# A change to a kernel

A Trainium2 kernel in raw Bass. Each change is traced through the code before it is run; then its result is given, and at the end why.

## The inputs

From the reference program:

~~~python
kernel_name = 'mk_seq_postln_d1_jaxref_r8_cc7ee3'
~~~

The reference program's inputs, by name, type and shape:

~~~text
L0_attn_x: float32 [4, 1024, 128]
L0_attn_Wq: float32 [128, 128]
L0_attn_bq: float32 [128]
L0_attn_Wk: float32 [128, 128]
L0_attn_bk: float32 [128]
L0_attn_Wv: float32 [128, 128]
L0_attn_bv: float32 [128]
L0_attn_Wo: float32 [128, 128]
L0_attn_bo: float32 [128]
L0_attn_phase_modulators: float32 [16, 16]
L0_attn_interference_weights: float32 [16]
L0_ffn_router_w: float32 [128, 9]
L0_ffn_router_b: float32 [9]
L0_ffn_w1: float32 [8, 128, 512]
L0_ffn_w2: float32 [8, 512, 128]
~~~

## The kernel

This version passes the check below. Parts that the changes do not touch are left out, as marked.

~~~python
from contextlib import ExitStack
import numpy as np
import concourse.bass as bass
from concourse import mybir
FP32 = mybir.dt.float32
I32 = mybir.dt.int32
ALU = mybir.AluOpType
ACT = mybir.ActivationFunctionType
AX = mybir.AxisListType
P = 128
B, S, E = 4, 1024, 128
H, D, W = 16, 8, 16
NE, F, NR = 8, 512, 9
KT = S // P
HALF = 512
NH = B * H
VC = 32
G = 4
QG = S // G
NCH = 2 * W
CK = KT // 2
SLOTS = 4
GT = 4
NG = B * S // (GT * P)
FC = F // P
TAIL = KT // GT
PAIRS = NH // 2
FIRST_PAIR = H // 2
SCALE = 1.0 / np.sqrt(D)
KERR = 2.7e-18 * 1000000.0
EPS = 1e-5
SAFE_SCORE = 9000.0
SAFE_PRODUCT = SAFE_SCORE / (SCALE * D)
MAGIC = 1.5 * 2.0 ** 23
TWO_PI = (6.28125, 0.0019352436065673828, 6.357301884918343e-08)
PI = 3.1415925
RSQRT_SEED = float(0x5F3759DF)
START = 1
SP_FULLS, SP_FREES = KT + 2, KT + 1
def build(nc, x, wq, bq, wk, bk, wv, bv, wo, bo, pm, iw, rw, rb, w1, w2, out):
    qt_dram = nc.dram_tensor("qt_scratch", (B, P, S), FP32, kind="Internal").ap()
    kt_dram = nc.dram_tensor("kt_scratch", (B, P, S), FP32, kind="Internal").ap()
    v_dram = nc.dram_tensor("v_scratch", (B, P, KT, E), FP32, kind="Internal").ap()
    att_dram = nc.dram_tensor("att_scratch", (B * S // P, P, E), FP32, kind="Internal").ap()
# ... lines 45 to 47 left out
    with ctx:
        def sb(name, shape, dt=FP32):
            return ctx.enter_context(nc.sbuf_tensor(name, shape, dt))
        def ps(name, shape):
            return ctx.enter_context(nc.psum_tensor(name, shape, FP32))
        def sem(name):
            return ctx.enter_context(nc.semaphore(name))
        ident = sb("ident", [P, P])
# ... lines 56 to 58 left out
        pm_sb = sb("pm_sb", [P, W * H])
        trig = sb("trig", [P, W * H])
        wl_weight = sb("wl_weight", [P, W])
        wq_sb, wk_sb, wv_sb, wo_sb = (sb(n, [P, E]) for n in ("wq_sb", "wk_sb", "wv_sb", "wo_sb"))
        bq_sb, bk_sb = sb("bq_sb", [P, 1]), sb("bk_sb", [P, 1])
        bv_sb, bo_sb = sb("bv_sb", [P, E]), sb("bo_sb", [P, E])
        rw_sb, rb_sb = sb("rw_sb", [P, NR]), sb("rb_sb", [P, NR])
        peak = sb("peak", [P, 2 * B])
# ... lines 67 to 74 left out
        ring = sb("ring", [P, SLOTS, CK * S])
        vh = sb("vh", [P, KT, VC])
        colmax = sb("colmax", [P, S])
        rowmax = sb("rowmax", [P, KT])
        numer = sb("numer", [P, 2, HALF])
        recip = sb("recip", [P, 4, 8])
        coef = sb("coef", [P, 4, 8])
        parts = sb("parts", [P, W, 8, D])
        att = sb("att", [P, KT, E])
        tile_w = sb("tile_w", [P, NE * F])
        tile_h = sb("tile_h", [P, NE * F])
        tile_x, tile_att, tile_attT, tile_z, tile_x1, tile_x1T, tile_out = (
            sb(n, [P, E]) for n in ("tile_x", "tile_att", "tile_attT", "tile_z", "tile_x1", "tile_x1T", "tile_out"))
        tile_small = sb("tile_small", [P, 96])
        pv = ps("pv", [P, 2, HALF])
        tr = ps("tr", [P, 2, HALF])
        sc = ps("sc", [P, 2, S])
        consts_loaded = sem("consts_loaded")
# ... lines 93 to 96 left out
        def apart(engine):
            engine.nop(nofuse=True)
# ... lines 99 to 104 left out
        peak_made = sem("peak_made")
        qkv_stored = sem("qkv_stored")
        peak_rows, peak_step = sem("peak_rows"), sem("peak_step")
        xa = scores[:, 0, 0, :].rearrange("p (t e) -> p t e", e=E)
        xT = scores[:, 0, 1, :]
        CONST_DMAS = 12
        def sync_setup(sp):
            def everywhere(ap, n):
                return ap.rearrange("(o n) -> o n", o=1).to_broadcast([P, n])
# ... lines 114 to 150 left out
        def scalar_setup(act):
            act.wait_ge(scale_step, 5)
            nc.scalar.activation(trig[:, :], trig[:, :], ACT.Sin, scale=0.5).then_inc(sine_ready, 1)
            act.wait_ge(consts_loaded, 16 * CONST_DMAS)
            act.preload_act_table(ACT.Exp)
            with act.Fori(0, B) as b:
                act.wait_ge(q_mm, b + 1)
                act.wait_ge(qkv_stored, 48 * b + START)
                act.wait_ge(peak_made, b + START)
                nc.scalar.activation(qt[:, :], sc[:, 1, :], ACT.Identity, bias=bq_sb[:, 0:1]).then_inc(q_made, 1)
                act.wait_ge(k_mm, b + 1)
                nc.scalar.activation(kt_[:, :], sc[:, 0, :], ACT.Identity, bias=bk_sb[:, 0:1]).then_inc(k_made, 1)
        def tensor_setup(pe):
            pe.wait_ge(consts_made, 1)
            pe.wait_ge(consts_loaded, 16 * CONST_DMAS)
            with pe.Fori(0, B) as b:
# ... lines 167 to 185 left out
                last.then_inc(v_mm, 1)
            pe.wait_ge(peak_step, 1)
            for i in range(2):
                last = nc.tensor.matmul(pv[0:1, 0, i * P:(i + 1) * P], peak[:, i:i + 1], ident[:, :],
                                        start=True, stop=True)
            last.then_inc(peak_rows, 1)
        def vector_setup(dve):
            dve.wait_ge(consts_loaded, 16 * CONST_DMAS)
            whole = colmax[:, 0:W * H]
            nc.vector.tensor_scalar(wl_weight[:, :], wl_weight[:, :], 1.0 / W, None, ALU.mult)
            nc.vector.tensor_scalar(whole, pm_sb[:, :], 1.0 / (2.0 * np.pi), MAGIC, ALU.mult, ALU.add).then_inc(scale_step, 1)
            dve.wait_ge(scale_step, 1)
            nc.vector.tensor_scalar(whole, whole, MAGIC, None, ALU.subtract).then_inc(scale_step, 1)
            src = pm_sb[:, :]
            for i, part in enumerate(TWO_PI):
                dve.wait_ge(scale_step, 2 + i)
                nc.vector.scalar_tensor_tensor(trig[:, :], whole, -part, src, ALU.mult, ALU.add).then_inc(scale_step, 1)
                src = trig[:, :]
            dve.wait_ge(sine_ready, 1)
            nc.vector.tensor_tensor(pm_sb[:, :], trig[:, :], trig[:, :], ALU.mult).then_inc(scale_step, 1)
            dve.wait_ge(scale_step, 6)
            nc.vector.tensor_scalar(trig[:, :], pm_sb[:, :], -2.0, 1.0, ALU.mult, ALU.add).then_inc(scale_step, 1)
            dve.wait_ge(scale_step, 7)
            nc.vector.tensor_tensor(pm_sb[:, :], trig[:, :], trig[:, :], ALU.mult).then_inc(scale_step, 1)
            dve.wait_ge(scale_step, 8)
            nc.vector.tensor_scalar(scales[:, :], pm_sb[:, :], SCALE, None, ALU.mult).then_inc(scale_step, 1)
            with dve.Fori(0, B) as b:
                dve.wait_ge(xT_ready, b + 1 + START)
                dve.wait_ge(v_mm, b + START)
                nc.vector.tensor_copy(xT, sc[:, 0, :]).then_inc(xT_made, 1)
                dve.wait_ge(v_mm, b + 1 + START)
                dve.wait_ge(qkv_stored, 48 * b + START)
                nc.vector.tensor_tensor(vv[:, :, :], tr[:, :, :].rearrange("p a (t e) -> p (a t) e", e=E),
                                        bv_sb[:, :].rearrange("p (o e) -> p o e", o=1).to_broadcast([P, KT, E]),
                                        ALU.add).then_inc(v_made, 1)
                dve.wait_ge(q_made, b + 1 + START)
                nc.vector.tensor_reduce(peak[:, bass.ds(b, 1)], qt[:, :], axis=AX.X, op=ALU.max,
                                        apply_absolute_value=True)
                dve.wait_ge(k_made, b + 1 + START)
                nc.vector.tensor_reduce(peak[:, bass.ds(b + B, 1)], kt_[:, :], axis=AX.X, op=ALU.max,
                                        apply_absolute_value=True).then_inc(peak_made, 1)
            dve.wait_ge(peak_made, B + START)
            nc.vector.tensor_reduce(recip[:, 0, 0:2], peak[:, :].rearrange("p (i b) -> p i b", b=B), axis=AX.X, op=ALU.max).then_inc(peak_made, 1)
            dve.wait_ge(peak_made, B + 1 + START)
            nc.vector.tensor_copy(peak[:, 0:2], recip[:, 0, 0:2]).then_inc(peak_step, 1)
            dve.wait_ge(peak_rows, 1)
            nc.vector.tensor_reduce(peak_row[:, :], pv[0:1, 0, 0:2 * P].rearrange("p (i q) -> p i q", q=P), axis=AX.X,
                                    op=ALU.max).then_inc(peak_step, 1)
            dve.wait_ge(peak_step, 2)
            nc.vector.tensor_tensor(product[:, :], peak_row[:, 0:1], peak_row[:, 1:2], ALU.mult).then_inc(peak_step, 1)
            dve.wait_ge(peak_step, 3)
            nc.vector.tensor_scalar(flag[:, :], product[:, :], SAFE_PRODUCT, None, ALU.is_lt).then_inc(flag_ready, 1)
        def stepper(dve, signal, base, counted):
            def then(ins):
                ins.then_inc(signal, 1)
                counted[0] += 1
                dve.wait_ge(signal, base + counted[0])
            return then
        def over_tiles(row, nt):
            n = row.shape[1]
            return row[:, :].rearrange("p (o n) -> p o n", o=1).to_broadcast([P, nt, n])
        def wide(a, nt):
            return a.rearrange("p (t o) -> p t o", o=1).to_broadcast([P, nt, NR])
        def norm_views(a, nt):
            cols = [a[:, i * nt:(i + 1) * nt] for i in range(8, 11)]
            return (a[:, 0:6 * nt].rearrange("p (t s) -> p t s", s=6), a[:, 6 * nt:8 * nt].rearrange("p (t s) -> p t s", s=2), *cols)
        def route_views(a, nt):
            return [a[:, i * NR * nt:(i + 1) * NR * nt].rearrange("p (t r) -> p t r", r=NR) for i in range(7)]
        def layer_norm(then, src, dst, nt, views, dve):
            stats, mv, var_, y_, t_ = views
            src, dst = (a.rearrange("p (t e) -> p t e", e=E) for a in (src, dst))
            for t in range(nt):
                last = nc.vector.bn_stats(stats[:, t, :], src[:, t, :])
            then(last)
            apart(dve)
            for t in range(nt):
                last = nc.vector.bn_aggr(mv[:, t, :], stats[:, t, :])
            then(last)
            then(nc.vector.tensor_scalar(var_, mv[:, :, 1], EPS, None, ALU.add))
            then(nc.vector.tensor_scalar(y_.bitcast(I32), var_.bitcast(I32), -0.5, RSQRT_SEED, ALU.mult, ALU.add))
            for _ in range(4):
                then(nc.vector.tensor_tensor(t_, y_, y_, ALU.mult))
                then(nc.vector.scalar_tensor_tensor(t_, t_, -0.5, var_, ALU.mult, ALU.mult))
                then(nc.vector.scalar_tensor_tensor(y_, t_, 1.5, y_, ALU.add, ALU.mult))
            for t in range(nt):
                last = nc.vector.tensor_scalar(dst[:, t, :], src[:, t, :], mv[:, t, 0:1], y_[:, t:t + 1], ALU.subtract, ALU.mult)
            return last
# ... lines 273 to 275 left out
            def pick(dst, src):
                then(nc.vector.tensor_reduce(m4, src, axis=AX.X, op=ALU.max))
                then(nc.vector.tensor_tensor(eq, src, wide(m4, nt), ALU.is_equal))
                then(nc.vector.tensor_tensor(eq, eq, over_tiles(rank, nt), ALU.mult))
                then(nc.vector.tensor_reduce(m4, eq, axis=AX.X, op=ALU.max))
                then(nc.vector.tensor_tensor(dst, eq, wide(m4, nt), ALU.is_equal))
# ... lines 282 to 291 left out
        t_lg, t_ex = t_route[0], t_route[1]
        t_four = [tile_small[:, i:i + 1] for i in range(74, 77)]
        qk_loaded, v_loaded = sem("qk_loaded"), sem("v_loaded")
        att_made, att_stored = sem("att_made"), sem("att_stored")
        def load_qk(sp, b):
            sp.dma_start(qt[:, :], qt_dram[bass.ds(b, 1)].rearrange("o p s -> p (o s)")).then_inc(qk_loaded, 16)
            sp.dma_start(kt_[:, :], kt_dram[bass.ds(b, 1)].rearrange("o p s -> p (o s)")).then_inc(qk_loaded, 16)
        def load_v(sp, b):
            sp.dma_start(vv[:, :, :], v_dram[bass.ds(b, 1)].rearrange("o p t e -> p (o t) e")).then_inc(v_loaded, 16)
        def store_att(sp, b):
            for hb in range(2):
                dst = att_dram[bass.ds(b * KT, KT)].rearrange("(g two) p e -> two p g e", two=2)[hb]
                sp.dma_start(dst, att[:, hb * G:(hb + 1) * G, :]).then_inc(att_stored, 16)
        km_ready = sem("km_ready")
        sc_full = sem("sc_full")
        sc_free = sem("sc_free")
        colmax_ready = sem("colmax_ready")
        diff_ready = sem("diff_ready")
        probs_ready = sem("probs_ready")
        slot_free = sem("slot_free")
        vh_ready = sem("vh_ready")
        pv_read = sem("pv_read")
        tr_full, tr_read = sem("tr_full"), sem("tr_read")
        norm_step = sem("norm_step")
        tile_in, tile_w1, tile_w2 = sem("tile_in"), sem("tile_w1"), sem("tile_w2")
        tile_attT_ready, tile_attT_made, tile_y = sem("tile_attT_ready"), sem("tile_attT_made"), sem("tile_y")
        tile_x1_made, tile_x1T_ready, tile_x1T_made = sem("tile_x1_made"), sem("tile_x1T_ready"), sem("tile_x1T_made")
        tile_logits, tile_logits_made, tile_exp = sem("tile_logits"), sem("tile_logits_made"), sem("tile_exp")
# ... lines 320 to 346 left out
        def copy_values(pool, n):
            pool.wait_ge(v_loaded, 16 * (n // H + 1))
            pool.wait_ge(slot_free, NCH * n + SLOTS)
            nc.gpsimd.tensor_copy(vh[:, :, 0:D], vv[:, :, bass.ds((n % H) * D, D)]).then_inc(vh_ready, 1)
        def pool_main(pool):
            pool.sem_inc(slot_free, SLOTS)
            with pool.Fori(0, H) as n:
                copy_values(pool, n)
            with pool.Fori(0, PAIRS - FIRST_PAIR) as i:
                copy_values(pool, 2 * (i + FIRST_PAIR))
                copy_values(pool, 2 * (i + FIRST_PAIR) + 1)
                pool.wait_ge(tile_done, i + 1)
                pool.dma_start(out_tiles[bass.ds(i, 1)].rearrange("o p e -> p (o e)"), tile_out[:, :]).then_inc(tile_stored, 16)
                pool.wait_ge(tile_stored, 16 * (i + 1))
                pool.sem_inc(tile_out_free, 1)
        def scalar_main(act):
            act.preload_act_table(ACT.Exp)
            scale_bits = scales[0:1, :].bitcast(I32)
            scale = act.alloc_register("scale")
            def quads(n, first, last):
                with act.Fori(first, last) as quad:
                    for i in range(8):
                        w, half = i // 2, i % 2
                        chunk = NCH * n + 8 * quad + i
                        if i < 2:
                            act.wait_ge(diff_ready, KT * n + CK * (half + 1))
                        if half == 0:
                            act.reg_load(scale, scale_bits[:, bass.ds((4 * quad + w) * H + n % H, 1)])
                        act.wait_ge(slot_free, chunk + 1)
                        apart(act)
                        nc.scalar.activation(ring[:, i % SLOTS, :],
                                             scores[:, bass.ds(n % 2, 1), half * CK:(half + 1) * CK, :].rearrange("p o k s -> p (o k s)"),
                                             ACT.Exp, scale=scale).then_inc(probs_ready, 1)
            with act.Fori(0, H) as n:
                quads(n, 0, 4)
            with act.Fori(0, PAIRS - FIRST_PAIR) as i:
                n = 2 * (i + FIRST_PAIR)
                quads(n, 0, 3)
                act.wait_ge(tile_logits_made, i + 1)
                nc.scalar.activation(t_ex, t_lg, ACT.Exp).then_inc(tile_exp, 1)
                quads(n, 3, 4)
                quads(n + 1, 0, 1)
                act.wait_ge(tile_hidden_copied, 4 * (i + 1))
                nc.scalar.activation(tile_h[:, :], tile_h[:, :], ACT.Gelu).then_inc(tile_gelu, 1)
                act.preload_act_table(ACT.Exp)
                quads(n + 1, 1, 4)
        def score_tile(pe, m, k, first=False):
            if k == 0:
                pe.wait_ge(km_ready, m + 1)
                if not first:
                    pe.wait_ge(sc_free, SP_FREES * m)
            elif k == 1:
                if not first:
                    pe.wait_ge(diff_ready, KT * m)
            else:
                pe.wait_ge(sc_free, SP_FREES * m + k - 1)
            for half in range(2):
                cols = slice(half * HALF, (half + 1) * HALF)
                last = nc.tensor.matmul(sc[:, k % 2, cols], km[:, k * P:(k + 1) * P], qt[:, cols], start=True, stop=True)
            last.then_inc(sc_full, 1)
        def transpose_colmax(pe, m, tile_no=None):
            pe.wait_ge(colmax_ready, m + 1)
            if tile_no is not None:
                pe.wait_ge(tile_hidden_copied, 4 * tile_no + 3)
            for t in range(KT):
                last = nc.tensor.transpose(sc[:, 0, t * P:(t + 1) * P], colmax[:, t * P:(t + 1) * P], ident[:, :])
            last.then_inc(sc_full, 1)
        def broadcast_rowmax(pe, m, slot_read=None):
            pe.wait_ge(sc_free, SP_FREES * (m + 1))
            if slot_read is not None:
                pe.wait_ge(*slot_read)
            for t in range(KT):
                last = nc.tensor.matmul(sc[:, 1, t * P:(t + 1) * P], rowmax[:, t:t + 1].to_broadcast([P, P]),
                                        ident[:, :], start=True, stop=True)
            last.then_inc(sc_full, 1)
        def weigh_values(pe, n, w):
            bank, cols = (w // 2) % 2, slice((w % 2) * QG, (w % 2 + 1) * QG)
            if w == 0:
                pe.wait_ge(vh_ready, n + 1)
            for half in range(2):
                i = 2 * w + half
                pe.wait_ge(probs_ready, NCH * n + i + 1 + START)
                for k in range(CK):
                    for g in range(G):
                        col = k * S + g * QG
                        last = nc.tensor.matmul(pv[g * VC:(g + 1) * VC, bank, cols], vh[:, half * CK + k, :],
                                                ring[:, i % SLOTS, col:col + QG],
                                                start=(half == 0 and k == 0), stop=(half == 1 and k == CK - 1))
                last.then_inc(slot_free, 1)
        def transpose_numer(pe, n, quad):
            pe.wait_ge(tr_read, 4 * n + quad + START)
            for pair in range(2):
                pe.wait_ge(pv_read, 8 * n + 2 * quad + pair + 1)
                for blk in range(4):
                    last = nc.tensor.transpose(tr[:, pair, blk * P:(blk + 1) * P],
                                               numer[:, pair, blk * P:(blk + 1) * P], ident[:, :])
            last.then_inc(tr_full, 1)
        def tile_part_one(pe, i, m, wi):
            if wi == 0:
                pe.wait_ge(tile_in, 32 * (i + 1))
                pe.wait_ge(sc_free, SP_FREES * m + KT)
                nc.tensor.transpose(sc[:, 0, 0:P], tile_att[:, :], ident[:, :]).then_inc(tile_attT_ready, 1)
            elif wi == 1:
                pe.wait_ge(tile_attT_made, i + 1)
                nc.tensor.matmul(sc[:, 1, 0:E], tile_attT[:, :], wo_sb[:, :], start=True, stop=True).then_inc(tile_y, 1)
            elif wi == 2:
                pe.wait_ge(tile_x1_made, i + 1 + START)
                nc.tensor.transpose(sc[:, 0, 0:P], tile_x1[:, :], ident[:, :]).then_inc(tile_x1T_ready, 1)
            elif wi == 3:
                pe.wait_ge(tile_x1T_made, i + 1)
                nc.tensor.matmul(sc[:, 1, 0:NR], tile_x1T[:, :], rw_sb[:, :], start=True, stop=True).then_inc(tile_logits, 1)
                tile_slice(pe, i, 0)
        def tile_slice(pe, i, k):
            if k == 0:
                pe.wait_ge(tile_w1, 16 * (i + 1))
            elif k == 1:
                pe.wait_ge(tile_logits_made, i + 1)
            else:
                pe.wait_ge(tile_hidden_copied, 4 * i + k - 1)
            for j in range(2 * FC):
                col = (2 * FC * k + j) * P
                last = nc.tensor.matmul(sc[:, k % 2, j * P:(j + 1) * P], tile_w[:, col:col + P], tile_x1T[:, :], start=True, stop=True)
            last.then_inc(tile_hidden, 1)
        def tile_part_two(pe, i, nxt, wi):
            if wi == 0:
                pe.wait_ge(tile_w2, 16 * (i + 1))
                pe.wait_ge(tile_gelu, i + 1)
                if nxt is not None:
                    pe.wait_ge(sc_free, SP_FREES * nxt + KT)
                else:
                    pe.wait_ge(diff_ready, KT * NH)
            for e in (2 * wi, 2 * wi + 1):
                for c in range(FC):
                    col = (e * FC + c) * P
                    last = nc.tensor.matmul(sc[:, 1, e * P:(e + 1) * P], tile_h[:, col:col + P], tile_w[:, col:col + P],
                                            start=(c == 0), stop=(c == FC - 1))
            if wi == 3:
                last.then_inc(tile_products, 1)
        def head_products(pe, n, nxt, tile_no=None, part=0):
            for quad in range(4):
                if quad == 3 and nxt is not None:
                    transpose_colmax(pe, nxt, tile_no if part == 1 else None)
                for wi in range(4):
                    if quad < 2 and nxt is not None:
                        score_tile(pe, nxt, 4 * quad + wi)
                    if quad == 2 and part == 1:
                        tile_part_one(pe, tile_no, nxt, wi)
                    weigh_values(pe, n, 4 * quad + wi)
                    if quad == 2 and part == 2:
                        tile_part_two(pe, tile_no, nxt, wi)
                    if quad == 3 and wi == 0 and nxt is not None:
                        broadcast_rowmax(pe, nxt, [None, (tile_hidden_copied, 4 * tile_no + 4), (tile_added, tile_no + 1)][part]
                                         if part else None)
                if quad == 2 and part == 1:
                    for k in range(1, 4):
                        tile_slice(pe, tile_no, k)
                transpose_numer(pe, n, quad)
        def tensor_main(pe):
            pe.wait_ge(qk_loaded, 32)
            for k in range(KT):
                score_tile(pe, 0, k, first=True)
            transpose_colmax(pe, 0)
            broadcast_rowmax(pe, 0)
            with pe.Fori(0, H) as n:
                head_products(pe, n, n + 1)
            with pe.Fori(0, PAIRS - FIRST_PAIR - 1) as i:
                n = 2 * (i + FIRST_PAIR)
                head_products(pe, n, n + 1, i, 1)
                head_products(pe, n + 1, n + 2, i, 2)
            head_products(pe, NH - 2, NH - 1, PAIRS - FIRST_PAIR - 1, 1)
            head_products(pe, NH - 1, None, PAIRS - FIRST_PAIR - 1, 2)
        def mask_keys(dve, m, first=False):
            if not first:
                dve.wait_ge(sc_full, SP_FULLS * m - 2)
            dve.wait_ge(qk_loaded, 32 * (m // H + 1) if not first else 32)
            nc.vector.tensor_scalar(km[:, :], kt_[:, :], headmask[:, bass.ds(m % H, 1)], None, ALU.mult).then_inc(km_ready, 1)
        def copy_scores(dve, m, k):
            dve.wait_ge(sc_full, SP_FULLS * m + k + 1)
            nc.vector.tensor_copy(scores[:, bass.ds(m % 2, 1), k, :].rearrange("p o s -> p (o s)"), sc[:, k % 2, :]).then_inc(sc_free, 1)
        def column_max(dve, m, r):
            dve.wait_ge(sc_free, SP_FREES * m + KT)
            apart(dve)
            last = nc.vector.tensor_reduce(colmax[:, r * QG:(r + 1) * QG],
                                           scores[:, bass.ds(m % 2, 1), :, r * QG:(r + 1) * QG].rearrange("p o k q -> p (o q) k"),
                                           axis=AX.X, op=ALU.max)
            if r == G - 1:
                last.then_inc(colmax_ready, 1)
        def row_max(dve, m):
            dve.wait_ge(sc_full, SP_FULLS * m + KT + 1)
            nc.vector.tensor_reduce(rowmax[:, :], sc[:, 0, :].rearrange("p (t k) -> p t k", k=P), axis=AX.X,
                                    op=ALU.max).then_inc(sc_free, 1)
        def subtract_max(dve, m, k):
            if k == 0:
                dve.wait_ge(sc_full, SP_FULLS * (m + 1))
            tile_ = scores[:, bass.ds(m % 2, 1), k, :].rearrange("p o s -> p (o s)")
            nc.vector.tensor_tensor(tile_, tile_, sc[:, 1, :], ALU.subtract).then_inc(diff_ready, 1)
        def copy_numer(dve, n, quad, pair):
            dve.wait_ge(slot_free, SLOTS + NCH * n + 8 * quad + 4 * (pair + 1))
            dve.wait_ge(tr_full, 4 * n + quad + START)
            nc.vector.tensor_copy(numer[:, pair, :], pv[:, pair, :]).then_inc(pv_read, 1)
        def normalise(dve, n, quad):
            dve.wait_ge(tr_full, 4 * n + quad + 1 + START)
            blocks = tr[:, :, :].rearrange("p a (m c) -> p (a m) c", c=VC)
            nc.vector.reciprocal(recip[:, :, :].rearrange("p w t -> p (w t)"),
                                 blocks[:, :, D]).then_inc(norm_step, 1)
            dve.wait_ge(norm_step, 8 * n + 2 * quad + 1)
            nc.vector.tensor_tensor(coef[:, :, :], recip[:, :, :],
                                    wl_weight[:, 4 * quad:4 * quad + 4].rearrange("p (w o) -> p w o", o=1).to_broadcast([P, 4, 8]),
                                    ALU.mult).then_inc(norm_step, 1)
            dve.wait_ge(norm_step, 8 * n + 2 * quad + 2)
            nc.vector.tensor_tensor(parts[:, 4 * quad:4 * quad + 4, :, :].rearrange("p w t d -> p (w t) d"), blocks[:, :, 0:D],
                                    coef[:, :, :].rearrange("p w (t o) -> p (w t) o", o=1).to_broadcast([P, 32, D]),
                                    ALU.mult).then_inc(tr_read, 1)
        def sum_wavelengths(dve, n):
            dve.wait_ge(tr_read, 4 * (n + 1) + START)
            dve.wait_ge(att_stored, 32 * (n // H) + START)
            nc.vector.tensor_reduce(att[:, :, bass.ds((n % H) * D, D)], parts[:, :, :, :].rearrange("p w t d -> p t d w"),
                                    axis=AX.X, op=ALU.add).then_inc(att_made, 1)
        def tile_part_one_vector(dve, i, wi, then):
            if wi == 0:
                dve.wait_ge(tile_in, 32 * (i + 1))
                dve.wait_ge(tile_attT_ready, i + 1)
                nc.vector.tensor_copy(tile_attT[:, :], sc[:, 0, 0:P]).then_inc(tile_attT_made, 1)
                then(nc.vector.tensor_tensor(tile_z[:, :], tile_x[:, :], bo_sb[:, :], ALU.add))
            elif wi == 1:
                dve.wait_ge(tile_y, i + 1)
                then(nc.vector.tensor_tensor(tile_z[:, :], tile_z[:, :], sc[:, 1, 0:E], ALU.add))
                layer_norm(then, tile_z[:, :], tile_x1[:, :], 1, t_norm, dve).then_inc(tile_x1_made, 1)
            elif wi == 2:
                dve.wait_ge(tile_x1T_ready, i + 1)
                nc.vector.tensor_copy(tile_x1T[:, :], sc[:, 0, 0:P]).then_inc(tile_x1T_made, 1)
            elif wi == 3:
                dve.wait_ge(tile_logits, i + 1)
                then(nc.vector.tensor_tensor(t_lg, sc[:, 1, 0:NR].rearrange("p (t r) -> p t r", r=NR), over_tiles(rb_sb, 1), ALU.add))
                then(nc.vector.tensor_reduce(t_four[0], t_lg, axis=AX.X, op=ALU.max))
                nc.vector.tensor_tensor(t_lg, t_lg, wide(t_four[0], 1), ALU.subtract).then_inc(tile_logits_made, 1)
        def copy_hidden(dve, i, k):
            dve.wait_ge(tile_hidden, 4 * i + k + 1)
            if k == 0:
                dve.wait_ge(tile_products, i + START)
            nc.vector.tensor_copy(tile_h[:, k * S:(k + 1) * S], sc[:, k % 2, :]).then_inc(tile_hidden_copied, 1)
        def tile_gates(dve, i, then):
            dve.wait_ge(tile_exp, i + 1)
            route(then, t_route, t_four, 1)
            then(nc.vector.scalar_tensor_tensor(tile_z[:, :], tile_x1[:, :], t_route[6][:, 0, NE:NE + 1], tile_x1[:, :], ALU.mult, ALU.add))
        def tile_finish(dve, i, then):
            dve.wait_ge(tile_products, i + 1 + START)
            for e in range(NE - 1):
                then(nc.vector.scalar_tensor_tensor(tile_z[:, :], sc[:, 1, e * P:(e + 1) * P], t_route[6][:, 0, e:e + 1],
                                                    tile_z[:, :], ALU.mult, ALU.add))
            e = NE - 1
            nc.vector.scalar_tensor_tensor(tile_z[:, :], sc[:, 1, e * P:(e + 1) * P], t_route[6][:, 0, e:e + 1],
                                           tile_z[:, :], ALU.mult, ALU.add).then_inc(tile_added, 1)
            dve.wait_ge(tile_added, i + 1)
            dve.wait_ge(tile_out_free, i + START)
            layer_norm(then, tile_z[:, :], tile_out[:, :], 1, t_norm, dve).then_inc(tile_done, 1)
        def vector_head(dve, n, nxt, i=None, part=0, then=None):
            if nxt is not None:
                mask_keys(dve, nxt)
                dve.wait_ge(probs_ready, NCH * n + START)
            for quad in range(4):
                for wi in range(4):
# ... lines 609 to 615 left out
                        else:
                            for k in range(3 * (wi - 1), min(3 * wi, KT)):
                                subtract_max(dve, nxt, k)
                    if quad == 2 and part == 1:
                        tile_part_one_vector(dve, i, wi, then)
                    if wi % 2 == 1:
                        copy_numer(dve, n, quad, wi // 2)
                if quad == 2 and part == 1:
                    for k in range(4):
                        copy_hidden(dve, i, k)
                if quad == 2 and part == 2:
                    tile_finish(dve, i, then)
                normalise(dve, n, quad)
# ... lines 629 to 642 left out
            def pair(i, last):
                n = 2 * (i + FIRST_PAIR)
                counted = [0]
                then = stepper(dve, tile_step, TILE_STEPS * i, counted)
                vector_head(dve, n, n + 1, i, 1, then)
                vector_head(dve, n + 1, None if last else n + 2, i, 2, then)
                assert counted[0] == TILE_STEPS, counted
# ... lines 650 to 652 left out
        TILE_STEPS = 60
# ... lines 654 to 664 left out
        GEN_STEPS = 11
        def sync_general(sp):
            with sp.Fori(0, B) as b:
                sp.wait_ge(att_made, H * KT * b + START)
                load_qk(sp, b)
                load_v(sp, b)
                sp.wait_ge(att_made, H * KT * (b + 1) + START)
                store_att(sp, b)
# ... lines 673 to 690 left out
        def scalar_general(act):
            with act.Fori(0, NH * KT) as j:
                with act.Fori(0, W) as w:
                    act.wait_ge(gen_angle, j * W + w + 1)
                    nc.scalar.activation(g_c, g_t, ACT.Sin, scale=0.5).then_inc(gen_sine, 1)
                    act.wait_ge(gen_shifted, j * W + w + 1)
                    nc.scalar.activation(g_p, g_t, ACT.Exp, bias=g_neg, accum_out=g_z).then_inc(gen_exp, 1)
        def vector_general(dve):
            with dve.Fori(0, NH) as n:
                with dve.Fori(0, KT) as t:
# ... lines 701 to 710 left out
                    with dve.Fori(0, W) as w:
# ... lines 712 to 734 left out
                        dve.wait_ge(gen_step, done + 10)
                        nc.vector.tensor_reduce(g_neg, g_t, axis=AX.X, op=ALU.max, negate=True).then_inc(gen_shifted, 1)
                        dve.wait_ge(gen_exp, i + 1)
                        nc.vector.reciprocal(g_max, g_z).then_inc(gen_step, 1)
                        dve.wait_ge(gen_step, done + 11)
                        nc.vector.tensor_tensor(g_coef, g_max, wl_weight[:, bass.ds(w, 1)], ALU.mult).then_inc(gen_weighed, 1)
                        dve.wait_ge(gen_weighed, 2 * i + 1)
                        nc.vector.scalar_tensor_tensor(g_acc, g_p, g_coef, g_acc, ALU.mult, ALU.add).then_inc(gen_weighed, 1)
                        dve.wait_ge(gen_weighed, 2 * i + 2)
                        apart(dve)
                    dve.wait_ge(gen_tr, j + 1 + START)
                    nc.vector.tensor_copy(g_pT, sc[:, 1, :]).then_inc(gen_tr_read, 1)
                    dve.wait_ge(gen_pv, j + 1)
                    dve.wait_ge(att_stored, 32 * (n // H) + START)
                    nc.vector.tensor_copy(att[:, bass.ds((t % 2) * G + t // 2, 1), bass.ds((n % H) * D, D)].rearrange("p o d -> p (o d)"),
                                          pv[:, 0, 0:D]).then_inc(att_made, 1)
        weights = ring[:, :, :].rearrange("p s c -> p (s c)")
        w1_sb = weights[:, 0:NE * F].rearrange("p (e f) -> p e f", f=F)
        w2_sb = weights[:, NE * F:2 * NE * F].rearrange("p (e c d) -> p e c d", e=NE, d=E)
        pool_area = scores[:, :, :, :].rearrange("p a k s -> p (a k s)")
        def area(i, n=1):
            return pool_area[:, i * HALF:(i + n) * HALF]
# ... lines 757 to 784 left out
        def hidden(pe, g, e):
            for c in range(FC):
                i = e * FC + c
                if i < 4:
                    pe.wait_ge(ff_gelu, NE * FC * g + START)
                else:
                    pe.wait_ge(ff_gelu, NE * FC * g + i - 3 + START)
                nc.tensor.matmul(sc[:, (i // 2) % 2, (i % 2) * HALF:(i % 2 + 1) * HALF], w1_sb[:, e, c * P:(c + 1) * P], x1T,
                                 start=True, stop=True).then_inc(ff_hidden, 1)
        def expert_out(pe, g, e):
            pe.wait_ge(ff_gelu, NE * FC * g + (e + 1) * FC + START)
            pe.wait_ge(ff_added, (NE * g + e - 1 if e >= 1 else NE * g) + START)
            for t in range(GT):
                for c in range(FC):
                    last = nc.tensor.matmul(tr[:, e % 2, t * P:(t + 1) * P], hT[:, e % 2, c, t * P:(t + 1) * P], w2_sb[:, e, c, :],
                                            start=(c == 0), stop=(c == FC - 1))
            last.then_inc(ff_expert, 1)
# ... lines 802 to 873 left out
        FF_STEPS = 53
        @block.sync
        def _(sp):
            sync_setup(sp)
            sp.wait_ge(qkv_stored, 48 * B + START)
            sp.wait_ge(flag_ready, 1)
            safe = sp.value_load(flag[0:1, 0:1], min_val=0, max_val=1)
            with sp.If(safe == 1):
                sync_main(sp)
                sync_ff(sp, TAIL)
            with sp.Else():
                sync_general(sp)
                sync_ff(sp, NG)
        @block.gpsimd
        def _(pool):
            pool_setup(pool)
            pool.wait_ge(flag_ready, 1)
            safe = pool.value_load(flag[0:1, 0:1], min_val=0, max_val=1)
            with pool.If(safe == 1):
                pool_main(pool)
            with pool.Else():
                pool.nop()
        @block.scalar
        def _(act):
            scalar_setup(act)
            act.wait_ge(flag_ready, 1)
            safe = act.value_load(flag[0:1, 0:1], min_val=0, max_val=1)
            with act.If(safe == 1):
                scalar_main(act)
                scalar_ff(act, TAIL)
            with act.Else():
                scalar_general(act)
                scalar_ff(act, NG)
        @block.tensor
        def _(pe):
            tensor_setup(pe)
            pe.wait_ge(flag_ready, 1)
            safe = pe.value_load(flag[0:1, 0:1], min_val=0, max_val=1)
            with pe.If(safe == 1):
                tensor_main(pe)
                tensor_ff(pe, TAIL)
            with pe.Else():
                tensor_general(pe)
                tensor_ff(pe, NG)
        @block.vector
        def _(dve):
            vector_setup(dve)
            dve.wait_ge(flag_ready, 1)
            safe = dve.value_load(flag[0:1, 0:1], min_val=0, max_val=1)
            with dve.If(safe == 1):
                vector_main(dve)
                vector_ff(dve, TAIL)
            with dve.Else():
                vector_general(dve)
                vector_ff(dve, NG)
_INS = ["L0_attn_x", "L0_attn_Wq", "L0_attn_bq", "L0_attn_Wk", "L0_attn_bk", "L0_attn_Wv", "L0_attn_bv",
        "L0_attn_Wo", "L0_attn_bo", "L0_attn_phase_modulators", "L0_attn_interference_weights",
        "L0_ffn_router_w", "L0_ffn_router_b", "L0_ffn_w1", "L0_ffn_w2"]
def lay_out(name, a):
    a = np.asarray(a)
    if name == "L0_ffn_w1":
        a = a.transpose(1, 0, 2)
    elif name == "L0_ffn_w2":
        a = a.reshape(NE, FC, P, E).transpose(2, 0, 1, 3)
    return np.ascontiguousarray(a)
def kernel(**inputs):
# ... lines 940 to 943 left out
    for name in _INS:
        a = lay_out(name, inputs[name])
        arrays[f"in_{name}"] = a
        args.append(nc.dram_tensor(f"in_{name}", a.shape, mybir.dt.from_np(a.dtype), kind="ExternalInput").ap())
    args.append(nc.dram_tensor("out", (B, S, E), FP32, kind="ExternalOutput").ap())
# ... lines 949 to 952 left out
~~~

## The check

Each version is built for the chip and then run in the instruction-level simulator with its race detector on. The run must end, and the outputs must be finite and agree with the reference within bounds. A version can fail by a data race, a semaphore race, a deadlock, NaN or inf, wrong values, a read of memory that it has not written, or a refusal by the build. The simulator fills memory that was never written with NaN and refuses most reads of bytes that still belong to an earlier tile.

## Change 1, to the kernel above

~~~diff
--- before.py
+++ after.py
@@ -59,6 +59,7 @@
         pm_sb = sb("pm_sb", [P, W * H])
         trig = sb("trig", [P, W * H])
         wl_weight = sb("wl_weight", [P, W])
+        wl_wide = sb("wl_wide", [P, W // 2, 8, 2])
         wq_sb, wk_sb, wv_sb, wo_sb = (sb(n, [P, E]) for n in ("wq_sb", "wk_sb", "wv_sb", "wo_sb"))
         bq_sb, bk_sb = sb("bq_sb", [P, 1]), sb("bk_sb", [P, 1])
         bv_sb, bo_sb = sb("bv_sb", [P, E]), sb("bo_sb", [P, E])
@@ -77,9 +78,9 @@
         colmax = sb("colmax", [P, S])
         rowmax = sb("rowmax", [P, KT])
         numer = sb("numer", [P, 2, HALF])
-        recip = sb("recip", [P, 4, 8])
-        coef = sb("coef", [P, 4, 8])
-        parts = sb("parts", [P, W, 8, D])
+        recip = sb("recip", [P, 32])
+        coef = sb("coef", [P, 32])
+        parts = sb("parts", [P, W // 2, 8, 2, D])
         att = sb("att", [P, KT, E])
         tile_w = sb("tile_w", [P, NE * F])
         tile_h = sb("tile_h", [P, NE * F])
@@ -192,7 +193,8 @@
         def vector_setup(dve):
             dve.wait_ge(consts_loaded, 16 * CONST_DMAS)
             whole = colmax[:, 0:W * H]
-            nc.vector.tensor_scalar(wl_weight[:, :], wl_weight[:, :], 1.0 / W, None, ALU.mult)
+            nc.vector.tensor_scalar(wl_wide[:, :, :, :], wl_weight[:, :].rearrange("p (a o w) -> p a o w", o=1, w=2).to_broadcast([P, W // 2, 8, 2]),
+                                    1.0 / W, None, ALU.mult)
             nc.vector.tensor_scalar(whole, pm_sb[:, :], 1.0 / (2.0 * np.pi), MAGIC, ALU.mult, ALU.add).then_inc(scale_step, 1)
             dve.wait_ge(scale_step, 1)
             nc.vector.tensor_scalar(whole, whole, MAGIC, None, ALU.subtract).then_inc(scale_step, 1)
@@ -209,6 +211,7 @@
             nc.vector.tensor_tensor(pm_sb[:, :], trig[:, :], trig[:, :], ALU.mult).then_inc(scale_step, 1)
             dve.wait_ge(scale_step, 8)
             nc.vector.tensor_scalar(scales[:, :], pm_sb[:, :], SCALE, None, ALU.mult).then_inc(scale_step, 1)
+            nc.vector.tensor_scalar(wl_weight[:, :], wl_weight[:, :], 1.0 / W, None, ALU.mult)
             with dve.Fori(0, B) as b:
                 dve.wait_ge(xT_ready, b + 1 + START)
                 dve.wait_ge(v_mm, b + START)
@@ -225,9 +228,9 @@
                 nc.vector.tensor_reduce(peak[:, bass.ds(b + B, 1)], kt_[:, :], axis=AX.X, op=ALU.max,
                                         apply_absolute_value=True).then_inc(peak_made, 1)
             dve.wait_ge(peak_made, B + START)
-            nc.vector.tensor_reduce(recip[:, 0, 0:2], peak[:, :].rearrange("p (i b) -> p i b", b=B), axis=AX.X, op=ALU.max).then_inc(peak_made, 1)
+            nc.vector.tensor_reduce(recip[:, 0:2], peak[:, :].rearrange("p (i b) -> p i b", b=B), axis=AX.X, op=ALU.max).then_inc(peak_made, 1)
             dve.wait_ge(peak_made, B + 1 + START)
-            nc.vector.tensor_copy(peak[:, 0:2], recip[:, 0, 0:2]).then_inc(peak_step, 1)
+            nc.vector.tensor_copy(peak[:, 0:2], recip[:, 0:2]).then_inc(peak_step, 1)
             dve.wait_ge(peak_rows, 1)
             nc.vector.tensor_reduce(peak_row[:, :], pv[0:1, 0, 0:2 * P].rearrange("p (i q) -> p i q", q=P), axis=AX.X,
                                     op=ALU.max).then_inc(peak_step, 1)
@@ -299,9 +302,9 @@
         def load_v(sp, b):
             sp.dma_start(vv[:, :, :], v_dram[bass.ds(b, 1)].rearrange("o p t e -> p (o t) e")).then_inc(v_loaded, 16)
         def store_att(sp, b):
-            for hb in range(2):
-                dst = att_dram[bass.ds(b * KT, KT)].rearrange("(g two) p e -> two p g e", two=2)[hb]
-                sp.dma_start(dst, att[:, hb * G:(hb + 1) * G, :]).then_inc(att_stored, 16)
+            for qh in range(2):
+                sp.dma_start(att_dram[bass.ds(b * KT + 4 * qh, 4)].rearrange("q p e -> p q e"),
+                             att[:, :, :].rearrange("p (qb qh) e -> p qh qb e", qh=2)[:, qh]).then_inc(att_stored, 16)
         km_ready = sem("km_ready")
         sc_full = sem("sc_full")
         sc_free = sem("sc_free")
@@ -362,21 +365,21 @@
         def scalar_main(act):
             act.preload_act_table(ACT.Exp)
             scale_bits = scales[0:1, :].bitcast(I32)
-            scale = act.alloc_register("scale")
+            scale = [act.alloc_register(f"scale_{w2}") for w2 in range(2)]
             def quads(n, first, last):
                 with act.Fori(first, last) as quad:
                     for i in range(8):
-                        w, half = i // 2, i % 2
-                        chunk = NCH * n + 8 * quad + i
-                        if i < 2:
+                        pair, half, w2 = i // 4, (i // 2) % 2, i % 2
+                        w, chunk = 4 * quad + 2 * pair + w2, NCH * n + 8 * quad + i
+                        if i in (0, 2):
                             act.wait_ge(diff_ready, KT * n + CK * (half + 1))
                         if half == 0:
-                            act.reg_load(scale, scale_bits[:, bass.ds((4 * quad + w) * H + n % H, 1)])
+                            act.reg_load(scale[w2], scale_bits[:, bass.ds(w * H + n % H, 1)])
                         act.wait_ge(slot_free, chunk + 1)
                         apart(act)
                         nc.scalar.activation(ring[:, i % SLOTS, :],
                                              scores[:, bass.ds(n % 2, 1), half * CK:(half + 1) * CK, :].rearrange("p o k s -> p (o k s)"),
-                                             ACT.Exp, scale=scale).then_inc(probs_ready, 1)
+                                             ACT.Exp, scale=scale[w2]).then_inc(probs_ready, 1)
             with act.Fori(0, H) as n:
                 quads(n, 0, 4)
             with act.Fori(0, PAIRS - FIRST_PAIR) as i:
@@ -419,20 +422,18 @@
                 last = nc.tensor.matmul(sc[:, 1, t * P:(t + 1) * P], rowmax[:, t:t + 1].to_broadcast([P, P]),
                                         ident[:, :], start=True, stop=True)
             last.then_inc(sc_full, 1)
-        def weigh_values(pe, n, w):
-            bank, cols = (w // 2) % 2, slice((w % 2) * QG, (w % 2 + 1) * QG)
-            if w == 0:
+        def weigh_values(pe, n, pair, half):
+            if pair == 0 and half == 0:
                 pe.wait_ge(vh_ready, n + 1)
-            for half in range(2):
-                i = 2 * w + half
-                pe.wait_ge(probs_ready, NCH * n + i + 1 + START)
-                for k in range(CK):
-                    for g in range(G):
-                        col = k * S + g * QG
-                        last = nc.tensor.matmul(pv[g * VC:(g + 1) * VC, bank, cols], vh[:, half * CK + k, :],
-                                                ring[:, i % SLOTS, col:col + QG],
-                                                start=(half == 0 and k == 0), stop=(half == 1 and k == CK - 1))
-                last.then_inc(slot_free, 1)
+            pe.wait_ge(probs_ready, NCH * n + 4 * pair + 2 * half + 2 + START)
+            for k in range(CK):
+                for g in range(G):
+                    qh, w2 = g // 2, g % 2
+                    col = k * S + qh * HALF
+                    last = nc.tensor.matmul(pv[g * VC:(g + 1) * VC, pair % 2, :], vh[:, half * CK + k, :],
+                                            ring[:, 2 * half + w2, col:col + HALF],
+                                            start=(half == 0 and k == 0), stop=(half == 1 and k == CK - 1))
+            last.then_inc(slot_free, 2)
         def transpose_numer(pe, n, quad):
             pe.wait_ge(tr_read, 4 * n + quad + START)
             for pair in range(2):
@@ -441,27 +442,25 @@
                     last = nc.tensor.transpose(tr[:, pair, blk * P:(blk + 1) * P],
                                                numer[:, pair, blk * P:(blk + 1) * P], ident[:, :])
             last.then_inc(tr_full, 1)
-        def tile_part_one(pe, i, m, wi):
+        def tile_part_one(pe, i, n, wi):
             if wi == 0:
                 pe.wait_ge(tile_in, 32 * (i + 1))
-                pe.wait_ge(sc_free, SP_FREES * m + KT)
-                nc.tensor.transpose(sc[:, 0, 0:P], tile_att[:, :], ident[:, :]).then_inc(tile_attT_ready, 1)
+                pe.wait_ge(tr_read, 4 * n + 1 + START)
+                nc.tensor.transpose(tr[:, 0, 0:P], tile_att[:, :], ident[:, :]).then_inc(tile_attT_ready, 1)
             elif wi == 1:
                 pe.wait_ge(tile_attT_made, i + 1)
-                nc.tensor.matmul(sc[:, 1, 0:E], tile_attT[:, :], wo_sb[:, :], start=True, stop=True).then_inc(tile_y, 1)
+                nc.tensor.matmul(tr[:, 1, 0:E], tile_attT[:, :], wo_sb[:, :], start=True, stop=True).then_inc(tile_y, 1)
             elif wi == 2:
                 pe.wait_ge(tile_x1_made, i + 1 + START)
-                nc.tensor.transpose(sc[:, 0, 0:P], tile_x1[:, :], ident[:, :]).then_inc(tile_x1T_ready, 1)
+                nc.tensor.transpose(tr[:, 0, 0:P], tile_x1[:, :], ident[:, :]).then_inc(tile_x1T_ready, 1)
             elif wi == 3:
                 pe.wait_ge(tile_x1T_made, i + 1)
-                nc.tensor.matmul(sc[:, 1, 0:NR], tile_x1T[:, :], rw_sb[:, :], start=True, stop=True).then_inc(tile_logits, 1)
-                tile_slice(pe, i, 0)
-        def tile_slice(pe, i, k):
+                nc.tensor.matmul(tr[:, 1, 0:NR], tile_x1T[:, :], rw_sb[:, :], start=True, stop=True).then_inc(tile_logits, 1)
+        def tile_slice(pe, i, m, k):
             if k == 0:
                 pe.wait_ge(tile_w1, 16 * (i + 1))
-            elif k == 1:
-                pe.wait_ge(tile_logits_made, i + 1)
-            else:
+                pe.wait_ge(sc_free, SP_FREES * m + KT)
+            elif k >= 2:
                 pe.wait_ge(tile_hidden_copied, 4 * i + k - 1)
             for j in range(2 * FC):
                 col = (2 * FC * k + j) * P
@@ -489,17 +488,18 @@
                 for wi in range(4):
                     if quad < 2 and nxt is not None:
                         score_tile(pe, nxt, 4 * quad + wi)
+                    if quad == 1 and part == 1:
+                        tile_part_one(pe, tile_no, n, wi)
+                    weigh_values(pe, n, 2 * quad + wi // 2, wi % 2)
                     if quad == 2 and part == 1:
-                        tile_part_one(pe, tile_no, nxt, wi)
-                    weigh_values(pe, n, 4 * quad + wi)
+                        tile_slice(pe, tile_no, nxt, wi)
                     if quad == 2 and part == 2:
                         tile_part_two(pe, tile_no, nxt, wi)
                     if quad == 3 and wi == 0 and nxt is not None:
                         broadcast_rowmax(pe, nxt, [None, (tile_hidden_copied, 4 * tile_no + 4), (tile_added, tile_no + 1)][part]
                                          if part else None)
-                if quad == 2 and part == 1:
-                    for k in range(1, 4):
-                        tile_slice(pe, tile_no, k)
+                if quad == 1 and part == 1:
+                    pe.wait_ge(tile_logits_made, tile_no + 1)
                 transpose_numer(pe, n, quad)
         def tensor_main(pe):
             pe.wait_ge(qk_loaded, 32)
@@ -547,37 +547,36 @@
         def normalise(dve, n, quad):
             dve.wait_ge(tr_full, 4 * n + quad + 1 + START)
             blocks = tr[:, :, :].rearrange("p a (m c) -> p (a m) c", c=VC)
-            nc.vector.reciprocal(recip[:, :, :].rearrange("p w t -> p (w t)"),
-                                 blocks[:, :, D]).then_inc(norm_step, 1)
+            nc.vector.reciprocal(recip[:, :], blocks[:, :, D]).then_inc(norm_step, 1)
             dve.wait_ge(norm_step, 8 * n + 2 * quad + 1)
-            nc.vector.tensor_tensor(coef[:, :, :], recip[:, :, :],
-                                    wl_weight[:, 4 * quad:4 * quad + 4].rearrange("p (w o) -> p w o", o=1).to_broadcast([P, 4, 8]),
+            nc.vector.tensor_tensor(coef[:, :], recip[:, :],
+                                    wl_wide[:, 2 * quad:2 * quad + 2, :, :].rearrange("p a t w -> p (a t w)"),
                                     ALU.mult).then_inc(norm_step, 1)
             dve.wait_ge(norm_step, 8 * n + 2 * quad + 2)
-            nc.vector.tensor_tensor(parts[:, 4 * quad:4 * quad + 4, :, :].rearrange("p w t d -> p (w t) d"), blocks[:, :, 0:D],
-                                    coef[:, :, :].rearrange("p w (t o) -> p (w t) o", o=1).to_broadcast([P, 32, D]),
+            nc.vector.tensor_tensor(parts[:, 2 * quad:2 * quad + 2, :, :, :].rearrange("p a t w d -> p (a t w) d"), blocks[:, :, 0:D],
+                                    coef[:, :].rearrange("p (g o) -> p g o", o=1).to_broadcast([P, 32, D]),
                                     ALU.mult).then_inc(tr_read, 1)
         def sum_wavelengths(dve, n):
             dve.wait_ge(tr_read, 4 * (n + 1) + START)
             dve.wait_ge(att_stored, 32 * (n // H) + START)
-            nc.vector.tensor_reduce(att[:, :, bass.ds((n % H) * D, D)], parts[:, :, :, :].rearrange("p w t d -> p t d w"),
-                                    axis=AX.X, op=ALU.add).then_inc(att_made, 1)
+            nc.vector.tensor_reduce(att[:, :, bass.ds((n % H) * D, D)], parts[:, :, :, :, :].rearrange("p a t w d -> p t d a w"),
+                                    axis=AX.XY, op=ALU.add).then_inc(att_made, 1)
         def tile_part_one_vector(dve, i, wi, then):
             if wi == 0:
                 dve.wait_ge(tile_in, 32 * (i + 1))
                 dve.wait_ge(tile_attT_ready, i + 1)
-                nc.vector.tensor_copy(tile_attT[:, :], sc[:, 0, 0:P]).then_inc(tile_attT_made, 1)
+                nc.vector.tensor_copy(tile_attT[:, :], tr[:, 0, 0:P]).then_inc(tile_attT_made, 1)
                 then(nc.vector.tensor_tensor(tile_z[:, :], tile_x[:, :], bo_sb[:, :], ALU.add))
             elif wi == 1:
                 dve.wait_ge(tile_y, i + 1)
-                then(nc.vector.tensor_tensor(tile_z[:, :], tile_z[:, :], sc[:, 1, 0:E], ALU.add))
+                then(nc.vector.tensor_tensor(tile_z[:, :], tile_z[:, :], tr[:, 1, 0:E], ALU.add))
                 layer_norm(then, tile_z[:, :], tile_x1[:, :], 1, t_norm, dve).then_inc(tile_x1_made, 1)
             elif wi == 2:
                 dve.wait_ge(tile_x1T_ready, i + 1)
-                nc.vector.tensor_copy(tile_x1T[:, :], sc[:, 0, 0:P]).then_inc(tile_x1T_made, 1)
+                nc.vector.tensor_copy(tile_x1T[:, :], tr[:, 0, 0:P]).then_inc(tile_x1T_made, 1)
             elif wi == 3:
                 dve.wait_ge(tile_logits, i + 1)
-                then(nc.vector.tensor_tensor(t_lg, sc[:, 1, 0:NR].rearrange("p (t r) -> p t r", r=NR), over_tiles(rb_sb, 1), ALU.add))
+                then(nc.vector.tensor_tensor(t_lg, tr[:, 1, 0:NR].rearrange("p (t r) -> p t r", r=NR), over_tiles(rb_sb, 1), ALU.add))
                 then(nc.vector.tensor_reduce(t_four[0], t_lg, axis=AX.X, op=ALU.max))
                 nc.vector.tensor_tensor(t_lg, t_lg, wide(t_four[0], 1), ALU.subtract).then_inc(tile_logits_made, 1)
         def copy_hidden(dve, i, k):
@@ -616,13 +615,12 @@
                         else:
                             for k in range(3 * (wi - 1), min(3 * wi, KT)):
                                 subtract_max(dve, nxt, k)
-                    if quad == 2 and part == 1:
+                    if quad == 1 and part == 1:
                         tile_part_one_vector(dve, i, wi, then)
                     if wi % 2 == 1:
                         copy_numer(dve, n, quad, wi // 2)
-                if quad == 2 and part == 1:
-                    for k in range(4):
-                        copy_hidden(dve, i, k)
+                    if quad == 2 and part == 1:
+                        copy_hidden(dve, i, wi)
                 if quad == 2 and part == 2:
                     tile_finish(dve, i, then)
                 normalise(dve, n, quad)
@@ -746,7 +744,7 @@
                     nc.vector.tensor_copy(g_pT, sc[:, 1, :]).then_inc(gen_tr_read, 1)
                     dve.wait_ge(gen_pv, j + 1)
                     dve.wait_ge(att_stored, 32 * (n // H) + START)
-                    nc.vector.tensor_copy(att[:, bass.ds((t % 2) * G + t // 2, 1), bass.ds((n % H) * D, D)].rearrange("p o d -> p (o d)"),
+                    nc.vector.tensor_copy(att[:, bass.ds((t % 4) * 2 + t // 4, 1), bass.ds((n % H) * D, D)].rearrange("p o d -> p (o d)"),
                                           pv[:, 0, 0:D]).then_inc(att_made, 1)
         weights = ring[:, :, :].rearrange("p s c -> p (s c)")
         w1_sb = weights[:, 0:NE * F].rearrange("p (e f) -> p e f", f=F)
~~~

### Trace

**Step 1. The hunks.**
- New `wl_wide` [P, 8, 8, 2]; `recip`, `coef` become [P, 32]; `parts` becomes [P, 8, 8, 2, D], same bytes.
- `vector_setup`: the first op writes `wl_wide` from `wl_weight`; the in-place scaling of `wl_weight` moves behind the `scales` op; `recip` slices respelled.
- `store_att`: new tile order, still two DMAs on `att_stored`.
- `quads`: chunk order pair/half/w2, two scale registers, `diff_ready` waits at i = 0, 2.
- `weigh_values`: per (pair, half), 512 columns, `slot_free` += 2.
- `tile_part_one`: moves from `sc` to `tr`, waits `tr_read`; `tile_slice` takes the `sc_free` wait.
- `head_products`: part one in quad 1, one slice per wi in quad 2, new `tile_logits_made` wait.
- `normalise`, `sum_wavelengths`: new layouts, `AX.XY`.
- `tile_part_one_vector` reads `tr`; `vector_head` moves it to quad 1 and `copy_hidden` into the wi loop.
- General path: new `att` index.

**Step 2. Setup on the vector engine.** The `wl_wide` op reads `wl_weight` and carries no increment. Does the moved in-place write race it? The write follows `dve.wait_ge(scale_step, 8)`, which waits on later instructions of the same queue; the Trainium skill, "PSUM — Partial Sum Buffer", calls the VectorE queue strict FIFO. Eight completed, waited-for successors lie between the read and the write. `wl_wide` is taken before the scaling, so 1/W is applied once. Its first reader, `normalise`, sits behind `flag_ready` and many waits. The neighbours of the moved op (`scales`, `xT`) touch other bytes. Space grows by 128 × 4 = 512 bytes per partition.

**Step 3. The ring.** Quad 0 of head n: i = 0..3 give (w, half) = (0,0), (1,0), (0,1), (1,1) in slots 0..3; i = 4..7 give w = 2, 3 likewise. PE reads slot `2 * half + w2`, equal to `i % SLOTS`. It waits `probs_ready >= 32n + 4*pair + 2*half + 2 + START`: pair 0, half 0 needs chunks 0 and 1; pair 7, half 1 needs 32, the last. Do the steps of 2 starve ACT? `slot_free` starts at 4; chunks 4, 5 need 5, 6 and the first call gives 6; chunks 6, 7 need 7, 8 and the second gives 8. Sixteen calls give 32 per head, so `copy_values` (`NCH * n + SLOTS`) holds. `copy_numer` waits 4 + 32n + 8·quad + 4(pair+1), reached after the half 1 call of that pair. Values 6 and 8 are not merged: the second call needs only its own chunks, but each has one incrementer in PE order. `scale[w2]` is loaded at i = 0, 1, 4, 5 and reused at i = 2, 3, 6, 7 for the same w. Half 1 first appears at i = 2, where the wait for `KT * n + 8` stands.

**Step 4. The accumulation in `pv`.** Output `pv[g*32:(g+1)*32, pair % 2, :]` is 512 fp32, one bank, one quadrant per g. Each quadrant has one group, started at half 0, k 0; the skill's PSUM page says groups in different quadrants of a bank are independent. No `sc` or `tr` start between the halves touches these banks. Is a bank overwritten before `copy_numer` read it? Quad q+1's matmuls follow `transpose_numer(q)` in the PE queue, which waits `pv_read >= 8n + 2q + 2` for pair 1; that covers both banks.

**Step 5. Layout.** Partition group g = 2·qh + w2, columns are queries qh·512 + c. After the transpose of block blk, group index = a·16 + blk·4 + qh·2 + w2. With t = blk·2 + qh this is `(a t w)`: 16a + 2t + w. `wl_wide[a, t, w] = wl_weight[2a + w]`, and global a = 2·quad + pair gives wavelength 4·quad + 2·pair + w2, matching `quads`. `att[:, t]` holds query tile 4·qh + blk. `store_att` views `(qb qh)` and writes tile `4 * qh + qb`: t = 3 is blk 1, qh 1, tile 5. General path: tile 5 goes to (5 % 4)·2 + 1 = 3, the same.

**Step 6. The reduce operand.** `p t d a w` has four free dims (8, 8, 8, 2; steps 16, 1, 128, 8); the SBUF page describes an operand as a 4-D layout of step and count pairs, which this fills exactly. XY folds a and w, leaving [P, 8, 8] as `att` expects. The other views in `normalise` merge to contiguous dims, with one PSUM input each.

**Step 7. `tr` shared with part one, quad 1.** The first write to bank `tr[:, 0]` waits `tr_read >= 4n + 1 + START`, the third op of `normalise(n, 0)`; the same form as `transpose_numer` with quad = 1. For n = 16: 65 + START. wi 1 writes `tr[:, 1]` after `tile_attT_made`, issued on DVE after that `normalise`. wi 2 overwrites bank 0 after `tile_x1_made`, which lies behind the copy that gave `tile_attT_made`, already waited at wi 1. wi 3 overwrites bank 1; its reader was the add inside `then`, waited on DVE before the layer norm, so `tile_x1T_made` covers it. `transpose_numer(n, 1)` overwrites both banks after `tile_logits_made`, behind the `then` of the logits add. Bank 0's last reader gave `tile_x1T_made`. DVE and PE never share a bank unordered here.

**Step 8. Slices in `sc`, quad 2.** Slice 0 waits `sc_free >= SP_FREES*m + KT`, the eighth score copy, so both `sc` halves are free; the removed `tile_logits_made` wait at k = 1 guarded logits that now live in `tr`. Slices 2, 3 wait `tile_hidden_copied` 4i+1, 4i+2. `transpose_colmax` keeps 4i+3, `broadcast_rowmax` 4i+4. `tile_x1T` was waited at quad 1, wi 3.

**Step 9. Cycles.** Quad 1, PE: score, part one, weigh. DVE: score copy (lines 609–615, left out), part one vector, `copy_numer` at wi 1. `copy_numer` pair 0 needs weigh wi 1, which of the part-one signals at wi 1 and wi 2 needs only `tile_attT_made`, besides its `probs_ready` wait and the score tile's `sc_free` wait; PE wi 2 needs `tile_x1_made`, issued before that copy. `numer` is guarded by `tr_full`. Quad 2: `copy_hidden(0)` needs slice 0, behind weigh wi 0; slice 2 needs copy 0, slice 3 copy 1, which follows `copy_numer` pair 0, which needs weigh wi 1. Each need points backwards. ACT's `tile_logits_made` wait after three quads is met earlier than before. Part one of tile i now needs `tile_in` one quad sooner; the loads are in `sync_main`, left out, as is `tile_gates`' call. At i = 0, n = 16, batch 0's `att` was summed at the end of head 15, so printed lines allow the store and load before quad 1. For later i, the last readers of `tile_z`, `tile_w` and `tile_h`, including `tile_finish`, fall in quad 2 of the previous head. The `then` count is unchanged, so 60 stands.

**Step 10. Weighing.** No printed line shows an unordered access, a cycle or an index mismatch. The riskiest new access is `transpose_numer(n, 1)` overwriting `tr` while part one's logits are still read; `pe.wait_ge(tile_logits_made, tile_no + 1)` closes it. Remaining exposure: the four-dim XY reduce and the earlier `tile_in` demand on unseen loads. The version is expected to pass.

Verdict before the run: it passes the check (chance of passing: 72 in 100).

### Result

The version passed the check.

## Why change 1 passed

A near version failed with a data race:

~~~text
RaceCondition: Single-core race (core 0)
WRITE(wl_weight) without proper synchronization with prior op READ(wl_weight) which is DVE instruction #1, but this WRITE is only synchronized with DVE instructions through #0.
Prior Instruction I-4405 : DVE TensorScalarPtr wait:S[consts_loaded]>=192 out=[dt.float32@wl_wide_set:[[128, 128], [1, 128]]] in=[dt.float32@wl_weight_set:[[16, 128], [2, 8], [0, 8], [1, 2]], 0.0625] op0=AluOpType.mult reverse0=False op1=AluOpType.bypass reverse1=False apply_transpose=False is_tensor_scalar_addr=False is_scalar_tensor_tensor=False is_tensor_tensor_scan=False negate_second_output=False 
[cut]
~~~

From that version to this one:

~~~diff
--- before.py
+++ after.py
@@ -196,5 +196,4 @@
             nc.vector.tensor_scalar(wl_wide[:, :, :, :], wl_weight[:, :].rearrange("p (a o w) -> p a o w", o=1, w=2).to_broadcast([P, W // 2, 8, 2]),
                                     1.0 / W, None, ALU.mult)
-            nc.vector.tensor_scalar(wl_weight[:, :], wl_weight[:, :], 1.0 / W, None, ALU.mult)
             nc.vector.tensor_scalar(whole, pm_sb[:, :], 1.0 / (2.0 * np.pi), MAGIC, ALU.mult, ALU.add).then_inc(scale_step, 1)
             dve.wait_ge(scale_step, 1)
@@ -213,4 +212,5 @@
             dve.wait_ge(scale_step, 8)
             nc.vector.tensor_scalar(scales[:, :], pm_sb[:, :], SCALE, None, ALU.mult).then_inc(scale_step, 1)
+            nc.vector.tensor_scalar(wl_weight[:, :], wl_weight[:, :], 1.0 / W, None, ALU.mult)
             with dve.Fori(0, B) as b:
                 dve.wait_ge(xT_ready, b + 1 + START)
~~~

The weak place was `wl_weight`. The change adds a read of it, the `tensor_scalar` that fills `wl_wide`, while the in-place scaling of `wl_weight` stays for the general path. The read carries no increment. In the near version the in-place write came directly after it, and the message names that pair: WRITE(wl_weight) against the read in I-4405, "DVE instruction #1", with the write synchronized only "through #0".

The rule comes from the message: queue position alone does not order a write after a read on the vector engine; a semaphore wait or an explicit drain must cover the reading instruction, and the quoted numbers show that coverage is counted by position in the DVE queue. The two hunks move the write behind `dve.wait_ge(scale_step, 1)` and the later waits up to `dve.wait_ge(scale_step, 8)`. Each waits for a vector instruction issued after the `wl_wide` op, so the read is covered. The earlier kernel had no prior vector read of `wl_weight` at that place.

The Trainium skill, "VectorE: DVE Perf Modes", reports same-engine read-after-write as unsafe without a semaphore; for write-after-read it does not say. Behaviour on the chip: not run. The other new exposure, `tr` shared with `tile_part_one`, is held by `pe.wait_ge(tr_read, 4 * n + 1 + START)` and `pe.wait_ge(tile_logits_made, tile_no + 1)`.

The trace in hindsight. Step 2 decided it, naming the `wl_weight` pair and the `scale_step` waits. Step 10 ranked `tr` as riskiest; the near run failed on `wl_weight`.

Step 2's count of eight holds: `scale_step` 8 is reached by eight vector instructions after the `wl_wide` op (two on `whole`, three in the `TWO_PI` loop, three after `sine_ready`); the `scales` op adds a ninth increment that is not waited for before the write. Step 6 is false in "merge to contiguous dims, with one PSUM input each": `blocks[:, :, D]` steps by `VC` = 32 elements, and the `tensor_tensor` that writes `coef` reads `recip` and `wl_wide`, both in SBUF, so it has no PSUM input. The result does not depend on this.

Step 9 rested on left-out lines (`sync_main`, the score copies, the call of `tile_gates`). The pass settles both open doubts for the build and simulator: the `AX.XY` reduce over four free dims and the earlier `tile_in` wait.

To carry over. When a change adds a vector-engine read of a buffer that the same engine later overwrites in place, check that a semaphore wait on that read, or on a later compute instruction of that queue, or an explicit drain, stands before the write.
